# Rebalancing vector, scalar and pool work, and rescheduling the deferred softmax normalisation, in a hand-synchronised macaron block

A Trainium2 kernel in raw Bass, reviewed for correctness before it was run.

## The reference

~~~python
import numpy as np
import jax
import jax.numpy as jnp
def _softmax(x, axis=-1):
    return jax.nn.softmax(x, axis=axis)
def _gelu(x):
    return jax.nn.gelu(x, approximate=True)
def _silu(x):
    return jax.nn.silu(x)
def _sigmoid(x):
    return jax.nn.sigmoid(x)
def _layernorm(x, axis=-1, eps=1e-05):
    m = jnp.mean(x, axis=axis, keepdims=True)
    v = jnp.var(x, axis=axis, keepdims=True)
    return (x - m) / jnp.sqrt(v + eps)
def _scatter_add(tgt, idx, src, axis=0):
    return tgt.at[idx].add(src)
def _segment_sum(src, seg, n):
    return jax.ops.segment_sum(src, seg, n)
kernel_name = 'mk_macaron_d1_jaxref_r4_631313'
def setup_inputs(seed: int=0):
    np.random.seed(seed)
    _w = jnp.asarray
    def _L0_attn_setup():
        import jax, jax.numpy as jnp
        import numpy as np
        B, T, C, H = (2, 512, 256, 16)
        HS = C // H
        def _rope_cos_sin(t, hs):
            pos = jnp.arange(t, dtype=jnp.float32)[:, None]
            i = jnp.arange(1, hs // 2 + 1, dtype=jnp.float32)[None]
            theta = 1.0 / 10000.0 ** (2.0 * (i - 1.0) / hs)
            ang = pos * theta
            return (jnp.cos(ang), jnp.sin(ang))
        def _apply_rope(u, cos, sin):
            u2 = u.reshape(*u.shape[:-1], HS // 2, 2)
            x0, x1 = (u2[..., 0], u2[..., 1])
            c = cos[None, None]
            s = sin[None, None]
            r0 = x0 * c - x1 * s
            r1 = x0 * s + x1 * c
            return jnp.stack([r0, r1], axis=-1).reshape(u.shape)
        key = jax.random.key(seed)
        ks = jax.random.split(key, 5)
        return {'x': jax.random.normal(ks[0], (B, T, C), dtype=jnp.float32), 'W_qkv': jax.random.normal(ks[1], (C, 3 * C), dtype=jnp.float32) * 0.02, 'b_qkv': jax.random.normal(ks[2], (3 * C,), dtype=jnp.float32) * 0.02, 'W_proj': jax.random.normal(ks[3], (C, C), dtype=jnp.float32) * 0.02, 'b_proj': jax.random.normal(ks[4], (C,), dtype=jnp.float32) * 0.02}
    _L0_attn_in = _L0_attn_setup()
    def _L0_ffn_setup():
        import jax, jax.numpy as jnp
        import numpy as np
        DIM = 256
        def _reference_tuple_inner(x, W_r, W_k, W_v, mu_r, mu_k):
            B, T, C = x.shape
            x_prev = jnp.concatenate([jnp.zeros((B, 1, C), x.dtype), x[:, :-1, :]], axis=1)
            xr = mu_r * x + (1.0 - mu_r) * x_prev
            xk = mu_k * x + (1.0 - mu_k) * x_prev
            r = jax.nn.sigmoid(jnp.einsum('btc,dc->btd', xr, W_r))
            k = jnp.einsum('btc,dc->btd', xk, W_k)
            k_act = jnp.square(jax.nn.relu(k))
            out = r * jnp.einsum('btc,dc->btd', k_act, W_v)
            new_state = x[:, -1, :]
            return (out, new_state)
        key = jax.random.key(seed)
        ks = jax.random.split(key, 6)
        B, T, C = (8, 512, DIM)
        x = jax.random.normal(ks[0], (B, T, C), dtype=jnp.float32)
        s = 1.0 / np.sqrt(C)
        W_r = jax.random.uniform(ks[1], (C, C), jnp.float32, -s, s)
        W_k = jax.random.uniform(ks[2], (C, C), jnp.float32, -s, s)
        W_v = jax.random.uniform(ks[3], (C, C), jnp.float32, -s, s)
        mu_r = jax.random.uniform(ks[4], (C,), jnp.float32)
        mu_k = jax.random.uniform(ks[5], (C,), jnp.float32)
        return {'x': x, 'W_r': W_r, 'W_k': W_k, 'W_v': W_v, 'mu_r': mu_r, 'mu_k': mu_k}
    _L0_ffn_in = _L0_ffn_setup()
    _d = {'L0_attn_x': _L0_attn_in['x'], 'L0_attn_W_qkv': _L0_attn_in['W_qkv'], 'L0_attn_b_qkv': _L0_attn_in['b_qkv'], 'L0_attn_W_proj': _L0_attn_in['W_proj'], 'L0_attn_b_proj': _L0_attn_in['b_proj'], 'L0_ffn_W_r': _L0_ffn_in['W_r'], 'L0_ffn_W_k': _L0_ffn_in['W_k'], 'L0_ffn_W_v': _L0_ffn_in['W_v'], 'L0_ffn_mu_r': _L0_ffn_in['mu_r'], 'L0_ffn_mu_k': _L0_ffn_in['mu_k']}
    _x0 = _d['L0_attn_x']
    _d['L0_attn_x'] = jax.random.normal(jax.random.fold_in(jax.random.key(seed), 1), (16, 1024, 256), dtype=_x0.dtype)
    del _x0
    return _d
def reference(L0_attn_x, L0_attn_W_qkv, L0_attn_b_qkv, L0_attn_W_proj, L0_attn_b_proj, L0_ffn_W_r, L0_ffn_W_k, L0_ffn_W_v, L0_ffn_mu_r, L0_ffn_mu_k):
    def _L0_attn_ref(x, W_qkv, b_qkv, W_proj, b_proj):
        import jax, jax.numpy as jnp
        import numpy as np
        B, T, C, H = (2, 512, 256, 16)
        HS = C // H
        def _rope_cos_sin(t, hs):
            pos = jnp.arange(t, dtype=jnp.float32)[:, None]
            i = jnp.arange(1, hs // 2 + 1, dtype=jnp.float32)[None]
            theta = 1.0 / 10000.0 ** (2.0 * (i - 1.0) / hs)
            ang = pos * theta
            return (jnp.cos(ang), jnp.sin(ang))
        def _apply_rope(u, cos, sin):
            u2 = u.reshape(*u.shape[:-1], HS // 2, 2)
            x0, x1 = (u2[..., 0], u2[..., 1])
            c = cos[None, None]
            s = sin[None, None]
            r0 = x0 * c - x1 * s
            r1 = x0 * s + x1 * c
            return jnp.stack([r0, r1], axis=-1).reshape(u.shape)
        b, t, c = x.shape
        qkv = x @ W_qkv + b_qkv
        qkv = qkv.reshape(b, t, H, 3 * HS).transpose(0, 2, 1, 3)
        q, k, v = jnp.split(qkv, 3, axis=-1)
        cos, sin = _rope_cos_sin(t, HS)
        q = _apply_rope(q, cos, sin)
        k = _apply_rope(k, cos, sin)
        att = jnp.einsum('bhqd,bhkd->bhqk', q, k) / jnp.sqrt(jnp.float32(HS))
        causal = jnp.tril(jnp.ones((t, t), dtype=bool))[None, None]
        att = jnp.where(causal, att, jnp.float32(-1000000000.0))
        att = jax.nn.softmax(att, axis=-1)
        y = jnp.einsum('bhqk,bhkd->bhqd', att, v)
        y = y.transpose(0, 2, 1, 3).reshape(b, t, c)
        return y @ W_proj + b_proj
    def _L0_ffn_ref(x, W_r, W_k, W_v, mu_r, mu_k):
        import jax, jax.numpy as jnp
        import numpy as np
        DIM = 256
        def _reference_tuple_inner(x, W_r, W_k, W_v, mu_r, mu_k):
            B, T, C = x.shape
            x_prev = jnp.concatenate([jnp.zeros((B, 1, C), x.dtype), x[:, :-1, :]], axis=1)
            xr = mu_r * x + (1.0 - mu_r) * x_prev
            xk = mu_k * x + (1.0 - mu_k) * x_prev
            r = jax.nn.sigmoid(jnp.einsum('btc,dc->btd', xr, W_r))
            k = jnp.einsum('btc,dc->btd', xk, W_k)
            k_act = jnp.square(jax.nn.relu(k))
            out = r * jnp.einsum('btc,dc->btd', k_act, W_v)
            new_state = x[:, -1, :]
            return (out, new_state)
        return _reference_tuple_inner(x, W_r, W_k, W_v, mu_r, mu_k)[0]
    x = L0_attn_x
    x = x + 0.5 * _L0_ffn_ref(_layernorm(x, axis=-1), L0_ffn_W_r, L0_ffn_W_k, L0_ffn_W_v, L0_ffn_mu_r, L0_ffn_mu_k)
    x = x + _L0_attn_ref(_layernorm(x, axis=-1), L0_attn_W_qkv, L0_attn_b_qkv, L0_attn_W_proj, L0_attn_b_proj)
    x = x + 0.5 * _L0_ffn_ref(_layernorm(x, axis=-1), L0_ffn_W_r, L0_ffn_W_k, L0_ffn_W_v, L0_ffn_mu_r, L0_ffn_mu_k)
    return x
_drawn_inputs = setup_inputs
def setup_inputs(seed=0):
    import zlib
    import numpy as np
    out = dict(_drawn_inputs(seed))
    spreads = {}
    factors = {'L0_attn_W_qkv': 6.229,
     'L0_attn_b_qkv': 8.0,
     'L0_attn_W_proj': 5.011,
     'L0_attn_b_proj': 2.919,
     'L0_ffn_W_r': 3.173,
     'L0_ffn_mu_r': 6.379}
    for name, (base, spread) in spreads.items():
        noise = np.random.default_rng([zlib.crc32(name.encode()), seed]).standard_normal(out[name].shape)
        drawn = base * np.exp(spread * noise) if base else spread * noise
        out[name] = jnp.asarray(drawn.astype(out[name].dtype))
    for name, factor in factors.items():
        out[name] = (out[name] * factor).astype(out[name].dtype)
    return out
~~~

## The kernel before

This version passed the check below.

~~~python
from contextlib import ExitStack
import numpy as np
import concourse.bass as bass
import concourse.mybir as mybir
F32 = mybir.dt.float32
BF16 = mybir.dt.bfloat16
ALU = mybir.AluOpType
ACT = mybir.ActivationFunctionType
P = 128
B, T, C = 16, 1024, 256
H, HS = 16, 16
EPS = 1e-5
CC = C // P
TT = T // P
CH = 256
CT = CH // P
NCH = T // CH
G = 4
NG = H // G
QC = 512
NQC = T // QC
KQ = QC // P
TERMS_Q = (0, 0, 0, 1, 1, 2)
TERMS_K = (0, 1, 2, 0, 1, 0)
NT = len(TERMS_Q)
KR = NT * HS
NP = 3
VW = HS + 1
VPAD = 32 - VW
NEG = -1e30
SCALE = HS ** -0.5
class Event:
    def __init__(self, sem, value):
        self.sem, self.value = sem, value
class Counter:
    def __init__(self, sem):
        self.sem, self.value = sem, 0
    def bump(self, by):
        self.value += by
        return Event(self, self.value)
    def now(self):
        return Event(self, self.value)
class Queue:
    def __init__(self):
        self.ops, self.reached = [], {}
    def wait(self, *events):
        for e in events:
            if e is not None and self.reached.get(e.sem, 0) < e.value:
                self.reached[e.sem] = e.value
                self.ops.append(lambda eng, s=e.sem.sem, v=e.value: eng.wait_ge(s, v))
    def do(self, make, after=(), sig=None, by=1):
        self.wait(*after)
        if sig is None:
            self.ops.append(make)
            return None
        self.ops.append(lambda eng, s=sig.sem: make(eng).then_inc(s, by))
        return sig.bump(by)
    def play(self, eng):
        for op in self.ops:
            op(eng)
def macaron(nc, x, w_r, w_k, w_v, mu_r, mu_k, w_qk, b_qk, w_vv, b_v, w_p, b_p, rope_c, rope_s, out, nb=B):
    ctx = ExitStack()
    with ctx:
        def sb(name, shape, dt=F32):
            return ctx.enter_context(nc.sbuf_tensor(name, shape, dt))
        def counter(name):
            return Counter(ctx.enter_context(nc.semaphore(name)))
        XR = 3
        x_sb = sb("x_sb", [P, XR, TT, C])
        xt_sb = sb("xt_sb", [P, 2, CT, C])
        xn_sb = sb("xn_sb", [P, 2, CC, CH + 1])
        dif_sb = sb("dif_sb", [P, 2, CC, CH])
        xk_sb = sb("xk_sb", [P, 2, CC, CH])
        ka_sb = sb("ka_sb", [P, 2, CC, CH])
        st_sb = sb("st_sb", [P, 2, CT, 6])
        mv_sb = sb("mv_sb", [P, 2, CT, 2])
        rs_sb = sb("rs_sb", [P, 2, CT])
        mhalf_sb = sb("mhalf_sb", [P, CT])
        qb_sb = sb("qb_sb", [P, 2, 2, CH])
        sw_sb = sb("sw_sb", [P, 2, 2, CH])
        part_sb = sb("part_sb", [P, NP, 4, T], BF16)
        v_sb = sb("v_sb", [P, 2, TT, H * VW + VPAD])
        qr_sb = sb("qr_sb", [P, 2, G, T], BF16)
        kr_sb = sb("kr_sb", [P, 2, G, T], BF16)
        pt_sb = sb("pt_sb", [P, 2, G, QC])
        yt_sb = sb("yt_sb", [P, 2, QC])
        den_sb = sb("den_sb", [P, 2, QC])
        yn_sb = sb("yn_sb", [P, NG, T])
        mx_sb = sb("mx_sb", [P, 2, G * TT])
        mres_sb = sb("mres_sb", [P, 2, G * TT])
        mp_sb = sb("mp_sb", [P, 2, NP, G * TT], BF16)
        mt_sb = sb("mt_sb", [P, 2, P], BF16)
        junk_sb = sb("junk_sb", [P, T], BF16)
        wr_sb = sb("wr_sb", [P, CC, C])
        wk_sb = sb("wk_sb", [P, CC, C])
        wv_sb = sb("wv_sb", [P, CC, C])
        wqk_sb = sb("wqk_sb", [P, CC, 2 * C])
        wvv_sb = sb("wvv_sb", [P, CC, C])
        wp_sb = sb("wp_sb", [P, NG, C])
        mur_sb = sb("mur_sb", [P, CC])
        muk_sb = sb("muk_sb", [P, CC])
        bqk_sb = sb("bqk_sb", [P, 4])
        bv_sb = sb("bv_sb", [P, C])
        cos_sb = sb("cos_sb", [P, T])
        sin_sb = sb("sin_sb", [P, T])
        mask_sb = sb("mask_sb", [P, T], BF16)
        id_sb = sb("id_sb", [P, P])
        idb_sb = sb("idb_sb", [P, P], BF16)
        ps_s = ctx.enter_context(nc.psum_tensor("ps_s", [P, 2, QC], F32))
        ps_m = ctx.enter_context(nc.psum_tensor("ps_m", [P, 2, T], F32))
        ps_y = ctx.enter_context(nc.psum_tensor("ps_y", [P, QC], F32))
        ps_d = ctx.enter_context(nc.psum_tensor("ps_d", [P, QC], F32))
        consts = counter("consts")
        x_in = [[counter(f"x_in{r}_{c}") for c in range(NCH)] for r in range(XR)]
        x_out = [[counter(f"x_out{r}_{c}") for c in range(NCH)] for r in range(XR)]
        swapped = [counter("swapped_q"), counter("swapped_k")]
        rows_in = [counter("rows_in0"), counter("rows_in1")]
        mrows_in = [counter("mrows_in0"), counter("mrows_in1")]
        pe_score = counter("pe_score")
        pe_maxs = counter("pe_maxs")
        pe_pv = counter("pe_pv")
        pe_dense = counter("pe_dense")
        act_exp = counter("act_exp")
        act_dense = counter("act_dense")
        dve_max = counter("dve_max")
        dve_dense = counter("dve_dense")
        pool_mask = counter("pool_mask")
        pool_dense = counter("pool_dense")
        setup = counter("setup")
        setup_dve = counter("setup_dve")
        pe, act, dve, pool, sp = (Queue() for _ in range(5))
        def chunked(w):
            return w.rearrange("(c p) n -> p c n", p=P)
        ev_zero = pool.do(lambda e: e.memset(wp_sb[:, :, :], 0.0), sig=setup)
        const_loads = [
            (wr_sb[:, :, :], chunked(w_r)), (wk_sb[:, :, :], chunked(w_k)), (wv_sb[:, :, :], chunked(w_v)),
            (wqk_sb[:, :, :], chunked(w_qk)), (wvv_sb[:, :, :], chunked(w_vv)),
            (mur_sb[:, :], mu_r), (muk_sb[:, :], mu_k), (bqk_sb[:, :], b_qk),
            (bv_sb[:, :], b_v.broadcast_to([P, C])), (cos_sb[:, :], rope_c), (sin_sb[:, :], rope_s),
        ]
        def load_x(b, c):
            r = b % XR
            src = x[b].rearrange("(t p) c -> p t c", p=P)[:, c * CT:(c + 1) * CT, :]
            return sp.do(lambda e: e.dma_start(x_sb[:, r, c * CT:(c + 1) * CT, :], src),
                         after=[x_out[r][c].now()], sig=x_in[r][c], by=16)
        x_ready = {}
        for c in range(NCH):
            x_ready[0, c] = load_x(0, c)
        for dst, src in const_loads:
            sp.do(lambda e, d=dst, s=src: e.dma_start(d, s), sig=consts, by=16)
        sp.wait(ev_zero)
        for g in range(NG):
            for j in range(G):
                h = G * g + j
                sp.do(lambda e, g=g, j=j, h=h: e.dma_start(wp_sb[32 * j:32 * j + HS, g, :], w_p[h * HS:(h + 1) * HS, :]),
                      sig=consts, by=16)
        sp.do(lambda e: e.dma_start(wp_sb[HS:HS + 1, 0, :], b_p), sig=consts, by=16)
        ev_const = consts.now()
        for b in range(1, min(nb, XR)):
            for c in range(NCH):
                x_ready[b, c] = load_x(b, c)
        pool.do(lambda e: e.memset(id_sb[:, :], 0.0), sig=setup)
        pool.do(lambda e: e.memset(idb_sb[:, :], 0.0), sig=setup)
        ev_mz = pool.do(lambda e: e.memset(mask_sb[:, :], 0.0), sig=setup)
        pool.wait(ev_mz)
        for t in (id_sb, idb_sb):
            pool.do(lambda e, t=t: e.affine_select(out=t[:, :], in_=t[:, :], compare_op=ALU.not_equal, fill=1.0,
                                                   base=0, pattern=[[-1, P]], channel_multiplier=1), sig=setup)
        pool.do(lambda e: e.affine_select(out=mask_sb[:, T - P:T], in_=mask_sb[:, T - P:T], compare_op=ALU.is_ge,
                                          fill=NEG, base=0, pattern=[[-1, P]], channel_multiplier=1), sig=setup)
        ev_ones = dve.do(lambda e: e.memset(kr_sb[KR:KR + NP, :, :, :], 1.0), sig=setup_dve)
        pool.do(lambda e: e.memset(mhalf_sb[:, :], -0.5), sig=setup)
        ev_setup = pool.do(lambda e: e.memset(v_sb[:, :, :, :], 1.0), sig=setup)
        ev_wv = dve.do(lambda e: e.tensor_scalar(wv_sb[:, :, :], wv_sb[:, :, :], 0.25, None, ALU.mult),
                       after=[ev_const], sig=setup_dve)
        for q in (pe, act, dve, pool):
            q.wait(ev_const, ev_setup)
        pe.wait(ev_wv)
        free = {}
        def freed(*names):
            return [e for n in names for e in free.get(n, ())]
        def layernorm(b, c, s):
            r = b % XR
            ev = None
            for t in range(CT):
                tile = c * CT + t
                ev = dve.do(lambda e, t=t, tile=tile: e.bn_stats(st_sb[:, s, t, :], x_sb[:, r, tile, :]),
                            after=[x_ready[b, c]], sig=dve_dense)
            for t in range(CT):
                ev2 = dve.do(lambda e, t=t: e.bn_aggr(mv_sb[:, s, t, :], st_sb[:, s, t, :]),
                             after=[ev] + freed(("mv", s)), sig=dve_dense)
            ev = pool.do(lambda e: e.tensor_scalar(rs_sb[:, s, :], mv_sb[:, s, :, 1], EPS, None, ALU.add),
                         after=[ev2] + freed(("mv", s)), sig=pool_dense)
            ev = pool.do(lambda e: e.tensor_tensor(rs_sb[:, s, :], rs_sb[:, s, :], mhalf_sb[:, :], ALU.pow),
                         after=[ev], sig=pool_dense)
            for t in range(CT):
                tile = c * CT + t
                e3 = pool.do(lambda e, t=t, tile=tile: e.tensor_scalar(
                    xt_sb[:, s, t, :], x_sb[:, r, tile, :], mv_sb[:, s, t, 0:1], rs_sb[:, s, t:t + 1],
                    ALU.subtract, ALU.mult), after=[ev] + freed(("xt", s)), sig=pool_dense)
            free["mv", s] = [e3]
            return e3
        def transposed(s, ev_xt, ev_carry=None):
            pe.wait(ev_xt, *freed("ps_d"))
            for cc in range(CC):
                for t in range(CT):
                    last = (cc, t) == (CC - 1, CT - 1)
                    ev = pe.do(lambda e, cc=cc, t=t: e.transpose(
                        ps_d[:, cc * CH + t * P:cc * CH + (t + 1) * P], xt_sb[:, s, t, cc * P:(cc + 1) * P],
                        id_sb[:, :]), sig=pe_dense if last else None)
            free["xt", s] = [ev]
            e2 = act.do(lambda e: e.activation(xn_sb[:, s, :, 1:CH + 1],
                                               ps_d[:, :].rearrange("p (c n) -> p c n", c=CC), ACT.Copy),
                        after=[ev, ev_carry] + freed(("xn", s)), sig=act_dense)
            free["ps_d"] = [e2]
            return e2
        def product(parts, after):
            pe.wait(*after, *freed("ps_d"))
            for n, (cols, pairs) in enumerate(parts):
                for k, (l, r) in enumerate(pairs):
                    last = n == len(parts) - 1 and k == len(pairs) - 1
                    ev = pe.do(lambda e, cols=cols, l=l, r=r, k=k, m=len(pairs): e.matmul(
                        ps_d[:, cols], l, r, start=(k == 0), stop=(k == m - 1)), sig=pe_dense if last else None)
            return ev
        def halves(n):
            return slice(n * CH, (n + 1) * CH)
        def ffn_chunk(b, c, s):
            r = b % XR
            ev_xt = layernorm(b, c, s)
            yield
            src = xn_sb[:, s, :, CH:CH + 1]
            if c == 0:
                ev_carry = pool.do(lambda e: e.memset(xn_sb[:, s, :, 0:1], 0.0), after=freed(("xn", s)), sig=pool_dense)
            else:
                ev_carry = pool.do(lambda e: e.tensor_copy(xn_sb[:, s, :, 0:1], src), after=freed(("xn", s)),
                                   sig=pool_dense)
            ev_xn = transposed(s, ev_xt, ev_carry)
            yield
            cur, prev = xn_sb[:, s, :, 1:CH + 1], xn_sb[:, s, :, 0:CH]
            ev_d = pool.do(lambda e: e.tensor_tensor(dif_sb[:, s, :, :], cur, prev, ALU.subtract),
                           after=[ev_xn, ev_carry] + freed(("dif", s)), sig=pool_dense)
            for dst, mu, name in ((xk_sb, muk_sb, "xk"), (dif_sb, mur_sb, "dif")):
                for cc in range(CC):
                    ev = dve.do(lambda e, cc=cc, dst=dst, mu=mu: e.scalar_tensor_tensor(
                        out=dst[:, s, cc, :], in0=dif_sb[:, s, cc, :], scalar=mu[:, cc:cc + 1],
                        in1=xn_sb[:, s, cc, 0:CH], op0=ALU.mult, op1=ALU.add),
                        after=[ev_d, dve_dense.now()] + freed((name, s)), sig=dve_dense)
                if name == "xk":
                    ev_xk = ev
            ev_xr = ev
            free["xn", s] = [ev_xr, ev_d]
            yield
            ev = product([(halves(m), [(wk_sb[:, cc, m * P:(m + 1) * P], xk_sb[:, s, cc, :]) for cc in range(CC)])
                          for m in range(CC)], [ev_xk])
            free["xk", s] = [ev]
            ev_relu = act.do(lambda e: e.activation(ka_sb[:, s, :, :], ps_d[:, :].rearrange("p (c n) -> p c n", c=CC),
                                                    ACT.Relu), after=[ev] + freed(("ka", s)), sig=act_dense)
            free["ps_d"] = [ev_relu]
            ev_ka = pool.do(lambda e: e.tensor_tensor(ka_sb[:, s, :, :], ka_sb[:, s, :, :], ka_sb[:, s, :, :], ALU.mult),
                            after=[ev_relu], sig=pool_dense)
            yield
            ev = product([(halves(t), [(dif_sb[:, s, cc, t * P:(t + 1) * P], wr_sb[:, cc, :]) for cc in range(CC)])
                          for t in range(CT)], [ev_xr])
            free["dif", s] = [ev]
            ev_th = act.do(lambda e: e.activation(xt_sb[:, s, :, :], ps_d[:, :].rearrange("p (t n) -> p t n", t=CT),
                                                  ACT.Tanh, scale=0.5), after=[ev] + freed(("xt", s)), sig=act_dense)
            free["ps_d"] = [ev_th]
            yield
            ev = product([(halves(t), [(ka_sb[:, s, cc, t * P:(t + 1) * P], wv_sb[:, cc, :]) for cc in range(CC)])
                          for t in range(CT)], [ev_ka])
            free["ka", s] = [ev]
            ev_u = dve.do(lambda e: e.scalar_tensor_tensor(
                out=xt_sb[:, s, :, :], in0=xt_sb[:, s, :, :], scalar=1.0,
                in1=ps_d[:, :].rearrange("p (t n) -> p t n", t=CT), op0=ALU.add, op1=ALU.mult),
                after=[ev, ev_th], sig=dve_dense)
            free["ps_d"] = [ev_u]
            xc = x_sb[:, r, c * CT:(c + 1) * CT, :]
            x_ready[b, c] = pool.do(lambda e: e.tensor_tensor(xc, xc, xt_sb[:, s, :, :], ALU.add),
                                    after=[ev_u, x_ready[b, c]], sig=pool_dense)
            free["xt", s] = [x_ready[b, c]]
            yield
        def qkv_chunk(b, c, s):
            ev_xt = layernorm(b, c, s)
            yield
            ev_xn = transposed(s, ev_xt)
            yield
            qk = []
            for n in range(2):
                ev = product([(halves(m), [(wqk_sb[:, cc, (2 * n + m) * P:(2 * n + m + 1) * P],
                                            xn_sb[:, s, cc, 1:CH + 1]) for cc in range(CC)]) for m in range(2)], [ev_xn])
                for m in range(2):
                    eb = act.do(lambda e, m=m, n=n: e.activation(
                        qb_sb[:, n, m, :], ps_d[:, halves(m)], ACT.Identity, bias=bqk_sb[:, 2 * n + m:2 * n + m + 1]),
                        after=[ev] + freed(("qb", n)), sig=act_dense)
                free["ps_d"] = [eb]
                sp.wait(eb, *freed(("sw", n)))
                for q in range(4):
                    es = sp.do(lambda e, n=n, q=q: e.dma_start(
                        sw_sb[32 * q:32 * q + 32, n, :, :], qb_sb[32 * (q ^ 1):32 * (q ^ 1) + 32, n, :, :]),
                        sig=swapped[n], by=16)
                qk.append((eb, es))
                yield
            ev = product([(halves(t), [(xn_sb[:, s, cc, 1 + t * P:1 + (t + 1) * P], wvv_sb[:, cc, :])
                                       for cc in range(CC)]) for t in range(CT)], [ev_xn])
            free["xn", s] = [ev]
            for t in range(CT):
                dst = v_sb[:, b % 2, c * CT + t, 0:H * VW].rearrange("p (h w) -> p h w", w=VW)[:, :, 0:HS]
                ev2 = dve.do(lambda e, t=t, dst=dst: e.tensor_tensor(
                    dst, ps_d[:, halves(t)].rearrange("p (h d) -> p h d", d=HS),
                    bv_sb[:, :].rearrange("p (h d) -> p h d", d=HS), ALU.add),
                    after=[ev] + freed(("v", b % 2)), sig=dve_dense)
            free["ps_d"] = [ev2]
            v_ready[b] = ev2
            cols = slice(c * CH, (c + 1) * CH)
            for n in range(2):
                eb, es = qk[n]
                cos = cos_sb[:, cols].rearrange("p (o n) -> p o n", o=1).broadcast_to([P, 2, CH])
                sin = sin_sb[:, cols].rearrange("p (o n) -> p o n", o=1).broadcast_to([P, 2, CH])
                q, w = qb_sb[:, n, :, :], sw_sb[:, n, :, :]
                e1 = pool.do(lambda e, q=q, cos=cos: e.tensor_tensor(q, q, cos, ALU.mult), after=[eb, es], sig=pool_dense)
                e2 = dve.do(lambda e, w=w, sin=sin: e.tensor_tensor(w, w, sin, ALU.mult), after=[es], sig=dve_dense)
                yield
                e3 = dve.do(lambda e, q=q, w=w: e.tensor_tensor(q, q, w, ALU.add), after=[e1, e2], sig=dve_dense)
                free["sw", n] = [e3]
                part = [part_sb[:, i, 2 * n:2 * n + 2, cols] for i in range(NP)]
                e4 = act.do(lambda e, q=q, p=part: e.activation(p[0], q, ACT.Copy),
                            after=[e3] + freed("part"), sig=act_dense)
                e5 = pool.do(lambda e, q=q, p=part: e.tensor_tensor(q, q, p[0], ALU.subtract), after=[e4], sig=pool_dense)
                yield
                e6 = act.do(lambda e, q=q, p=part: e.activation(p[1], q, ACT.Copy), after=[e5], sig=act_dense)
                e7 = pool.do(lambda e, q=q, p=part: e.tensor_tensor(p[2], q, p[1], ALU.subtract), after=[e6],
                             sig=pool_dense)
                free["qb", n] = [e7]
                parts_ready[b] = parts_ready.get(b, []) + [e4, e6, e7]
                yield
        def proj_chunk(b, c):
            r = b % XR
            ev = product([(halves(t), [(yn_sb[:, g, (c * CT + t) * P:(c * CT + t + 1) * P], wp_sb[:, g, :])
                                       for g in range(NG)]) for t in range(CT)], y_ready[b])
            free["yn"] = [ev]
            xc = x_sb[:, r, c * CT:(c + 1) * CT, :]
            x_ready[b, c] = dve.do(lambda e: e.tensor_tensor(
                xc, xc, ps_d[:, :].rearrange("p (t n) -> p t n", t=CT), ALU.add),
                after=[ev, x_ready[b, c]], sig=dve_dense)
            free["ps_d"] = [x_ready[b, c]]
            yield
        def before_attention(b):
            for c in range(NCH):
                yield from ffn_chunk(b, c, 0)
            for c in range(NCH):
                yield from qkv_chunk(b, c, 0)
        def after_attention(b):
            for c in range(NCH):
                yield from proj_chunk(b, c)
            for c in range(NCH):
                yield from ffn_chunk(b, c, 1)
                r = b % XR
                dst = out[b].rearrange("(t p) c -> p t c", p=P)[:, c * CT:(c + 1) * CT, :]
                sp.do(lambda e, c=c, r=r, dst=dst: e.dma_start(dst, x_sb[:, r, c * CT:(c + 1) * CT, :]),
                      after=[x_ready[b, c]], sig=x_out[r][c], by=16)
                if b + XR < nb:
                    x_ready[b + XR, c] = load_x(b + XR, c)
        v_ready, parts_ready, y_ready = {}, {}, {}
        rows_ready, mrows_ready = {}, {}
        count = {"score": 0, "maxs": 0, "tick": 0, "y": 0}
        def gather_rows(n):
            b, g = divmod(n, NG)
            slot, m, base = n % 2, g // 2, 64 * (g % 2)
            sp.wait(*parts_ready[b], *freed(("rows", slot)))
            for dst, tile, terms in ((kr_sb, 2 + m, TERMS_K), (qr_sb, m, TERMS_Q)):
                for t, part in enumerate(terms):
                    ev = sp.do(lambda e, dst=dst, tile=tile, t=t, part=part: e.dma_start(
                        dst[t * HS:(t + 1) * HS, slot, :, :], part_sb[base:base + 64, part, tile, :]),
                        sig=rows_in[slot], by=16)
            rows_ready[n] = ev
            if g == NG - 1:
                free["part"] = [ev]
        def max_units(n):
            slot = n % 2
            for i in range(TT):
                for j in range(G):
                    u = count["maxs"]
                    count["maxs"] += 1
                    width = (i + 1) * P
                    pe.wait(rows_ready[n], *freed(("ps_m", u % 2)))
                    for k0 in range(0, width, QC):
                        k1 = min(width, k0 + QC)
                        ev = pe.do(lambda e, u=u, i=i, j=j, k0=k0, k1=k1: e.matmul(
                            ps_m[:, u % 2, k0:k1], qr_sb[0:KR, slot, j, i * P:(i + 1) * P],
                            kr_sb[0:KR, slot, j, k0:k1], start=True, stop=True),
                            sig=pe_maxs if k1 == width else None)
                    e2 = dve.do(lambda e, u=u, i=i, j=j, width=width: e.tensor_tensor_reduce(
                        junk_sb[:, 0:width], ps_m[:, u % 2, 0:width], mask_sb[:, T - width:T], 1.0, -3e38,
                        ALU.add, ALU.max, mx_sb[:, slot, j * TT + i:j * TT + i + 1]),
                        after=[ev, dve_max.now()] + freed(("mx", slot)), sig=dve_max)
                    free["ps_m", u % 2] = [e2]
                    yield
            hi, mid, lo = (mp_sb[:, slot, i, :] for i in range(NP))
            e1 = dve.do(lambda e: e.tensor_scalar(hi, mx_sb[:, slot, :], -1.0, None, ALU.mult),
                        after=[dve_max.now()] + freed(("mp", slot)), sig=dve_max)
            e1 = dve.do(lambda e: e.scalar_tensor_tensor(out=mres_sb[:, slot, :], in0=mx_sb[:, slot, :], scalar=-1.0,
                                                         in1=hi, op0=ALU.mult, op1=ALU.subtract), after=[e1], sig=dve_max)
            free["mx", slot] = [e1]
            e1 = dve.do(lambda e: e.tensor_copy(mid, mres_sb[:, slot, :]), after=[e1], sig=dve_max)
            ev_mp = dve.do(lambda e: e.tensor_tensor(lo, mres_sb[:, slot, :], mid, ALU.subtract), after=[e1], sig=dve_max)
            yield
            nrow = NP * G * TT
            mt_ps = ps_d[:, 0:P // 2].bitcast(BF16)
            ev = pe.do(lambda e: e.transpose(mt_ps[0:nrow, :], mp_sb[:, slot, :, :].rearrange("p i n -> p (i n)"),
                                             idb_sb[:, :]), after=[ev_mp] + freed("ps_d"), sig=pe_dense)
            free["mp", slot] = [ev]
            e2 = act.do(lambda e: e.activation(mt_sb[0:nrow, slot, :], mt_ps[0:nrow, :], ACT.Copy),
                        after=[ev] + freed(("mt", slot)), sig=act_dense)
            free["ps_d"] = [e2]
            for i in range(NP):
                e3 = sp.do(lambda e, i=i: e.dma_start(
                    qr_sb[KR + i:KR + i + 1, slot, :, :].rearrange("o j (i q) -> o (j i) q", q=P),
                    mt_sb[i * G * TT:(i + 1) * G * TT, slot, :]), after=[e2] + freed(("rows", slot)), sig=mrows_in[slot], by=16)
            free["mt", slot] = [e3]
            mrows_ready[n] = e3
            yield
        def normalise(b, g, qc, ev_pv):
            k = count["y"] % 2
            count["y"] += 1
            e1 = act.do(lambda e: e.activation(yt_sb[:, k, :], ps_y[:, :], ACT.Copy), after=[ev_pv] + freed(("yt", k)),
                        sig=act_dense)
            free["ps_y"] = [e1]
            def later():
                e2 = dve.do(lambda e: e.stream_shuffle(den_sb[:, k, :], yt_sb[:, k, :], [HS] * 32),
                            after=[e1] + freed(("den", k)), sig=dve_dense)
                e2 = dve.do(lambda e: e.reciprocal(den_sb[:, k, :], den_sb[:, k, :]), after=[e2], sig=dve_dense)
                e3 = pool.do(lambda e: e.tensor_tensor(yn_sb[:, g, qc * QC:(qc + 1) * QC], yt_sb[:, k, :],
                                                       den_sb[:, k, :], ALU.mult), after=[e2] + freed("yn"), sig=pool_dense)
                free["yt", k] = free["den", k] = [e3]
                y_ready[b] = [e3]
            return later
        def pv(tick):
            b, g, qc, kb, width, buf, ready = tick
            last_kb = KQ * (qc + 1) - 1
            pe.wait(ready, v_ready[b])
            if kb == 0:
                pe.wait(*freed("ps_y"))
            for j in range(G):
                col = (G * g + j) * VW
                ev = pe.do(lambda e, j=j, col=col: e.matmul(
                    ps_y[32 * j:32 * j + 32, QC - width:QC], v_sb[:, b % 2, kb, col:col + 32],
                    pt_sb[:, buf, j, 0:width], start=(kb == 0), stop=(kb == last_kb)),
                    sig=pe_pv if j == G - 1 else None)
            free["pt", buf] = [ev]
            free["v", b % 2] = [ev]
            if kb == last_kb:
                return normalise(b, g, qc, ev)
            return None
        def run(gen, n):
            for _ in range(n):
                if gen is None or next(gen, "end") == "end":
                    return
        def attention_tick(n, qc, kb, before, fill_max, fill_dense):
            b, g = divmod(n, NG)
            slot = n % 2
            buf = count["tick"] % 2
            count["tick"] += 1
            skip = max(0, kb - KQ * qc) * P
            width = QC - skip
            q0 = qc * QC + skip
            later = None
            evs = []
            for j in range(G):
                u = count["score"]
                count["score"] += 1
                ev = pe.do(lambda e, j=j, u=u: e.matmul(
                    ps_s[:, u % 2, 0:width], kr_sb[0:KR + NP, slot, j, kb * P:(kb + 1) * P],
                    qr_sb[0:KR + NP, slot, j, q0:q0 + width], start=True, stop=True),
                    after=[rows_ready[n], mrows_ready[n]] + freed(("ps_s", u % 2)), sig=pe_score)
                e2 = act.do(lambda e, j=j, u=u: e.activation(pt_sb[:, buf, j, 0:width], ps_s[:, u % 2, 0:width],
                                                             ACT.Exp, scale=SCALE),
                            after=[ev] + freed(("pt", buf)), sig=act_exp)
                free["ps_s", u % 2] = [e2]
                if j == 1:
                    fill_max(0)
                if j == 2:
                    if before is not None:
                        later = pv(before)
                    fill_dense()
            free["rows", slot] = [ev]
            ready = e2
            if kb >= KQ * qc:
                diag = pt_sb[:, buf, :, 0:P]
                ready = pool.do(lambda e: e.affine_select(out=diag, in_=diag, compare_op=ALU.is_ge, fill=0.0, base=0,
                                                          pattern=[[0, G], [1, P]], channel_multiplier=-1),
                                after=[e2], sig=pool_mask)
            fill_max(1)
            return (b, g, qc, kb, width, buf, ready), later
        run(before_attention(0), 10 ** 6)
        gather_rows(0)
        run(max_units(0), 10 ** 6)
        n_groups = nb * NG
        ticks = [(qc, kb) for qc in range(NQC) for kb in range(KQ * (qc + 1))]
        NTK = len(ticks)
        before, later = None, None
        for b in range(nb):
            pre = before_attention(b + 1) if b + 1 < nb else None
            post = after_attention(b - 1) if b > 0 else None
            n_pre, n_post = NCH * 6 + NCH * 9, NCH + NCH * 6
            done_pre = done_post = 0
            for g in range(NG):
                n = b * NG + g
                nxt = None
                for k, (qc, kb) in enumerate(ticks):
                    at = g * NTK + k
                    if k == 1 and n + 1 < n_groups:
                        nxt = max_units(n + 1)
                    def fill_max(half, k=k, nxt=None):
                        pass
                    want = 0 if nxt is None else -(-(G * TT) * min(k, NTK - 3) // (NTK - 3))
                    state = {"nxt": nxt, "k": k}
                    def fill_max(half, k=k, nxt=nxt):
                        if nxt is None:
                            return
                        if k <= NTK - 3:
                            lo, hi = (G * TT * (k - 1)) // (NTK - 3), (G * TT * k) // (NTK - 3)
                            mid = (lo + hi) // 2
                            run(nxt, (mid - lo) if half == 0 else (hi - mid))
                        elif k == NTK - 2:
                            run(nxt, 1)
                    def fill_dense(at=at):
                        nonlocal done_pre, done_post
                        goal = min(at + 1, NCH) + max(0, min(NCH * 6, NCH * 6 * (at + 1 - NCH) // (NG * NTK - 2 - NCH)))
                        run(post, goal - done_post)
                        done_post = goal
                        half = (NG - 2) * NTK
                        goal = NCH * 6 * min(at + 1, half) // half
                        if at + 1 > half:
                            goal += min(NCH * 9, NCH * 9 * (at + 1 - half) // (NTK - 1))
                        run(pre, goal - done_pre)
                        done_pre = goal
                    if k == 0 and n + 1 < n_groups:
                        if g == NG - 1:
                            run(pre, 10 ** 6)
                        gather_rows(n + 1)
                    tick, nl = attention_tick(n, qc, kb, before, fill_max, fill_dense)
                    if later is not None:
                        later()
                    before, later = tick, nl
                if nxt is not None:
                    run(nxt, 10 ** 6)
            run(post, 10 ** 6)
            run(pre, 10 ** 6)
        later2 = pv(before)
        if later is not None:
            later()
        later2()
        run(after_attention(nb - 1), 10 ** 6)
        for r in range(XR):
            for c in range(NCH):
                sp.wait(x_out[r][c].now())
        block = ctx.enter_context(nc.Block())
        @block.tensor
        def _(eng):
            pe.play(eng)
        @block.scalar
        def _(eng):
            act.play(eng)
        @block.vector
        def _(eng):
            dve.play(eng)
        @block.gpsimd
        def _(eng):
            pool.play(eng)
        @block.sync
        def _(eng):
            sp.play(eng)
def rope_tables():
    pos = np.arange(T, dtype=np.float32)[:, None]
    i = np.arange(1, HS // 2 + 1, dtype=np.float32)[None]
    theta = (np.float32(1.0) / np.float32(10000.0) ** (np.float32(2.0) * (i - np.float32(1.0)) / np.float32(HS))).astype(np.float32)
    ang = (pos * theta).astype(np.float32)
    cos, sin = np.cos(ang).T, np.sin(ang).T
    signed = np.stack([-sin, sin])
    cos = np.broadcast_to(cos[None, None, :, None, :], (2, 2, HS // 2, G, T))
    signed = np.broadcast_to(signed[None, :, :, None, :], (2, 2, HS // 2, G, T))
    return (np.ascontiguousarray(cos.reshape(P, T), dtype=np.float32),
            np.ascontiguousarray(signed.reshape(P, T), dtype=np.float32))
def kernel(L0_attn_x, L0_attn_W_qkv, L0_attn_b_qkv, L0_attn_W_proj, L0_attn_b_proj, L0_ffn_W_r, L0_ffn_W_k,
           L0_ffn_W_v, L0_ffn_mu_r, L0_ffn_mu_k):
    import concourse.bacc as bacc
    from concourse.bass_utils import run_bass_kernel_spmd
    x = np.ascontiguousarray(L0_attn_x)
    w = np.asarray(L0_attn_W_qkv).reshape(C, 2, 2, G, 3, HS // 2, 2)
    bq = np.asarray(L0_attn_b_qkv).reshape(2, 2, G, 3, HS // 2, 2)
    w_qk = w[:, :, :, :, 0:2].transpose(0, 4, 1, 2, 6, 5, 3).reshape(C, 2 * C)
    b_qk = bq[:, :, :, 0:2].transpose(3, 0, 1, 5, 4, 2).reshape(4, P).T
    w_v = np.asarray(L0_attn_W_qkv).reshape(C, H, 3, HS)[:, :, 2].reshape(C, C)
    b_v = np.asarray(L0_attn_b_qkv).reshape(H, 3, HS)[:, 2].reshape(1, C)
    rope_c, rope_s = rope_tables()
    arrays = {
        "x": x,
        "w_r": np.asarray(L0_ffn_W_r).T, "w_k": np.asarray(L0_ffn_W_k).T, "w_v": np.asarray(L0_ffn_W_v).T,
        "mu_r": np.asarray(L0_ffn_mu_r).reshape(CC, P).T, "mu_k": np.asarray(L0_ffn_mu_k).reshape(CC, P).T,
        "w_qk": w_qk, "b_qk": b_qk, "w_vv": w_v, "b_v": b_v,
        "w_p": np.asarray(L0_attn_W_proj), "b_p": np.asarray(L0_attn_b_proj).reshape(1, C),
        "rope_c": rope_c, "rope_s": rope_s,
    }
    arrays = {n: np.ascontiguousarray(a) for n, a in arrays.items()}
    nc = bacc.Bacc("TRN2", target_bir_lowering=False, num_devices=1)
    aps = {n: nc.dram_tensor(n, a.shape, mybir.dt.from_np(a.dtype), kind="ExternalInput").ap() for n, a in arrays.items()}
    out = nc.dram_tensor("out", x.shape, mybir.dt.from_np(x.dtype), kind="ExternalOutput").ap()
    macaron(nc, out=out, nb=x.shape[0], **aps)
    r = run_bass_kernel_spmd(nc, [arrays], core_ids=[0])
    return r.results[0]["out"]
~~~

## The change

The change takes load off the pool engine: the layernorm scaling moves to the vector engine and the squared ReLU moves to the scalar engine. The masked row-max now writes its elementwise result back over its own PSUM scores, so the scratch tile and the wait it forced between consecutive reductions both go away. The softmax denominator work becomes a generator that emits the reciprocal in four pieces over several attention ticks, so that it does not block the vector queue. The projection and second FFN of the previous batch start three ticks later to match.

~~~diff
--- before.py
+++ after.py
@@ -89,9 +89,8 @@
         mx_sb = sb("mx_sb", [P, 2, G * TT])
         mres_sb = sb("mres_sb", [P, 2, G * TT])
         mp_sb = sb("mp_sb", [P, 2, NP, G * TT], BF16)
         mt_sb = sb("mt_sb", [P, 2, P], BF16)
-        junk_sb = sb("junk_sb", [P, T], BF16)
         wr_sb = sb("wr_sb", [P, CC, C])
         wk_sb = sb("wk_sb", [P, CC, C])
         wv_sb = sb("wv_sb", [P, CC, C])
         wqk_sb = sb("wqk_sb", [P, CC, 2 * C])
@@ -194,11 +193,11 @@
             ev = pool.do(lambda e: e.tensor_tensor(rs_sb[:, s, :], rs_sb[:, s, :], mhalf_sb[:, :], ALU.pow),
                          after=[ev], sig=pool_dense)
             for t in range(CT):
                 tile = c * CT + t
-                e3 = pool.do(lambda e, t=t, tile=tile: e.tensor_scalar(
+                e3 = dve.do(lambda e, t=t, tile=tile: e.tensor_scalar(
                     xt_sb[:, s, t, :], x_sb[:, r, tile, :], mv_sb[:, s, t, 0:1], rs_sb[:, s, t:t + 1],
-                    ALU.subtract, ALU.mult), after=[ev] + freed(("xt", s)), sig=pool_dense)
+                    ALU.subtract, ALU.mult), after=[ev] + freed(("xt", s)), sig=dve_dense)
             free["mv", s] = [e3]
             return e3
         def transposed(s, ev_xt, ev_carry=None):
             pe.wait(ev_xt, *freed("ps_d"))
@@ -255,11 +254,11 @@
             free["xk", s] = [ev]
             ev_relu = act.do(lambda e: e.activation(ka_sb[:, s, :, :], ps_d[:, :].rearrange("p (c n) -> p c n", c=CC),
                                                     ACT.Relu), after=[ev] + freed(("ka", s)), sig=act_dense)
             free["ps_d"] = [ev_relu]
-            ev_ka = pool.do(lambda e: e.tensor_tensor(ka_sb[:, s, :, :], ka_sb[:, s, :, :], ka_sb[:, s, :, :], ALU.mult),
-                            after=[ev_relu], sig=pool_dense)
-            yield
+            yield
+            ev_ka = act.do(lambda e: e.activation(ka_sb[:, s, :, :], ka_sb[:, s, :, :], ACT.Square),
+                           after=[ev_relu], sig=act_dense)
             ev = product([(halves(t), [(dif_sb[:, s, cc, t * P:(t + 1) * P], wr_sb[:, cc, :]) for cc in range(CC)])
                           for t in range(CT)], [ev_xr])
             free["dif", s] = [ev]
             ev_th = act.do(lambda e: e.activation(xt_sb[:, s, :, :], ps_d[:, :].rearrange("p (t n) -> p t n", t=CT),
@@ -389,11 +388,11 @@
                             ps_m[:, u % 2, k0:k1], qr_sb[0:KR, slot, j, i * P:(i + 1) * P],
                             kr_sb[0:KR, slot, j, k0:k1], start=True, stop=True),
                             sig=pe_maxs if k1 == width else None)
                     e2 = dve.do(lambda e, u=u, i=i, j=j, width=width: e.tensor_tensor_reduce(
-                        junk_sb[:, 0:width], ps_m[:, u % 2, 0:width], mask_sb[:, T - width:T], 1.0, -3e38,
+                        ps_m[:, u % 2, 0:width], ps_m[:, u % 2, 0:width], mask_sb[:, T - width:T], 1.0, -3e38,
                         ALU.add, ALU.max, mx_sb[:, slot, j * TT + i:j * TT + i + 1]),
-                        after=[ev, dve_max.now()] + freed(("mx", slot)), sig=dve_max)
+                        after=[ev] + freed(("mx", slot)), sig=dve_max)
                     free["ps_m", u % 2] = [e2]
                     yield
             hi, mid, lo = (mp_sb[:, slot, i, :] for i in range(NP))
             e1 = dve.do(lambda e: e.tensor_scalar(hi, mx_sb[:, slot, :], -1.0, None, ALU.mult),
@@ -425,16 +424,21 @@
             e1 = act.do(lambda e: e.activation(yt_sb[:, k, :], ps_y[:, :], ACT.Copy), after=[ev_pv] + freed(("yt", k)),
                         sig=act_dense)
             free["ps_y"] = [e1]
             def later():
+                yield
                 e2 = dve.do(lambda e: e.stream_shuffle(den_sb[:, k, :], yt_sb[:, k, :], [HS] * 32),
                             after=[e1] + freed(("den", k)), sig=dve_dense)
-                e2 = dve.do(lambda e: e.reciprocal(den_sb[:, k, :], den_sb[:, k, :]), after=[e2], sig=dve_dense)
+                for piece in range(KQ):
+                    cols = slice(piece * P, (piece + 1) * P)
+                    e2 = dve.do(lambda e, cols=cols: e.reciprocal(den_sb[:, k, cols], den_sb[:, k, cols]), after=[e2],
+                                sig=dve_dense)
+                    yield
                 e3 = pool.do(lambda e: e.tensor_tensor(yn_sb[:, g, qc * QC:(qc + 1) * QC], yt_sb[:, k, :],
                                                        den_sb[:, k, :], ALU.mult), after=[e2] + freed("yn"), sig=pool_dense)
                 free["yt", k] = free["den", k] = [e3]
                 y_ready[b] = [e3]
-            return later
+            return later()
         def pv(tick):
             b, g, qc, kb, width, buf, ready = tick
             last_kb = KQ * (qc + 1) - 1
             pe.wait(ready, v_ready[b])
@@ -524,9 +528,9 @@
                         elif k == NTK - 2:
                             run(nxt, 1)
                     def fill_dense(at=at):
                         nonlocal done_pre, done_post
-                        goal = min(at + 1, NCH) + max(0, min(NCH * 6, NCH * 6 * (at + 1 - NCH) // (NG * NTK - 2 - NCH)))
+                        goal = max(0, min(at - 2, NCH)) + max(0, min(NCH * 6, NCH * 6 * (at - 2 - NCH) // (NG * NTK - 5 - NCH)))
                         run(post, goal - done_post)
                         done_post = goal
                         half = (NG - 2) * NTK
                         goal = NCH * 6 * min(at + 1, half) // half
@@ -538,19 +542,19 @@
                         if g == NG - 1:
                             run(pre, 10 ** 6)
                         gather_rows(n + 1)
                     tick, nl = attention_tick(n, qc, kb, before, fill_max, fill_dense)
-                    if later is not None:
-                        later()
-                    before, later = tick, nl
+                    run(later, 3)
+                    before = tick
+                    if nl is not None:
+                        run(later, 10)
+                        later = nl
                 if nxt is not None:
                     run(nxt, 10 ** 6)
             run(post, 10 ** 6)
             run(pre, 10 ** 6)
-        later2 = pv(before)
-        if later is not None:
-            later()
-        later2()
+        run(later, 10)
+        run(pv(before), 10)
         run(after_attention(nb - 1), 10 ** 6)
         for r in range(XR):
             for c in range(NCH):
                 sp.wait(x_out[r][c].now())
~~~

## The check

The check is the build for the chip, then a run in the instruction-level simulator with its race detector on. The run must end, and the outputs must be finite and agree with the reference within bounds. The ways it can end:

A. it passes
B. a data race: two accesses to the same memory (SBUF, PSUM or DRAM) that nothing orders, a PSUM bank conflict among them
C. a semaphore race: a wait that different increments can meet, or an increment or clear that is not ordered with a wait and can change what the wait sees
D. deadlock or hang: instructions wait on each other for ever, whether the build finds the cycle, the simulator stops, or the run times out
E. NaN or inf turns up in an output or on the way
F. wrong values: finite, but they differ from the reference by more than the check allows
G. a read of memory that was never written or still holds another tile's data, or an access out of bounds
H. the build refuses the kernel: no space, an operand or instruction that the hardware rules do not allow, or a check of the builder such as low-precision accumulation
I. the chip stops the program with an error

## The review, before the run

**Projection against normalisation (`yn_sb`, single-buffered).** This is the riskiest place, because `y_ready`, `free["yn"]`, `free["yt", k]` and `free["den", k]` are now set later in emission order.
- The generator needs six `next` calls: an empty step, shuffle plus piece 0, pieces 1 to 3, then the pool multiply. It gets three per tick, starting the tick after `later = nl`.
- The last normalise of batch b-1 is created in tick 0 of batch b. Its multiply is emitted at the end of tick 2, which sets the final `y_ready[b-1]`.
- The new goal is 0 at `at=2` and 1 at `at=3`, so `proj_chunk(b-1, 0)` is emitted after that.
- The four projections are emitted at `at` = 3, 4, 5 and 6. The FFN term is clamped to 0 while `at - 2 - NCH` is at most 0.
- The first `yn_sb` overwrite of batch b comes from the normalise created in tick 4. It takes steps 1 to 3 after tick 5 and steps 4 to 6 after tick 6.
- `fill_dense()` runs inside `attention_tick`, before `run(later, 3)`. So projection 3 sets `free["yn"]` before the multiply reads `freed("yn")`. There is no slack here, but the order is correct.

**`yt_sb` and `den_sb`, two slots.** Normalises are created at k=0 and k=4 and finish at k=2 and k=6. Slot k is reused two normalises later, after its generator has set the free events. `run(later, 10)` also drains the old generator before replacement. At the end, `run(pv(before), 10)` exceeds six steps. `run` handles `None` and exhausted generators.

**In-place row-max on `ps_m`.**
- PE waits `freed(("ps_m", u % 2))` before writing, and DVE waits the PE event `ev`.
- Each half of `ps_m` is 1024 fp32, exactly two banks, so PE on u+1 uses other banks than DVE on u.
- The output is fp32 in PSUM, with one PSUM input and one SBUF input, which the PSUM page of the Trainium skill permits. DVE writes leave the written-bits alone, and every matmul here uses `start=True`.
- The dropped `dve_max.now()` protected `junk_sb`, which has no other use. The `mx_sb` columns are disjoint. The following `hi` operation still waits `dve_max.now()`, and slot reuse waits `freed(("mx", slot))`.

**Layernorm scaling on DVE.**
- The instruction waits the pool `pow` event, which itself follows `bn_aggr`. DVE already waited `x_ready` at `bn_stats`.
- `free["mv", s] = [e3]` is now a DVE event. Both the next `bn_aggr` and the pool's next write of `rs_sb` wait on it.
- `xt_sb` reuse waits either the PE transpose or the pool residual add, through `freed(("xt", s))`.
- The later in-place write of `x_sb` follows `ev_u`, a later DVE instruction. For the qkv read it follows the projection matmuls.
- `st_sb` reuse is ordered, because `e3` waits a pool event that follows `bn_aggr`.

**Square on ACT.** It waits `ev_relu`, signals `act_dense` from the scalar queue, and the `wv` product waits `ev_ka`. The next ReLU waits the PE event in `free["ka", s]`. The yield was moved, not added, so a chunk still has six steps. No `ps_d` use straddles a yield.

**Semaphores and deadlock.** Each changed counter is still incremented by one engine only (`dve_dense` by DVE, `act_dense` by ACT). `dve_dense` reaches about 180 per batch, 2880 in total. Every wait names an event emitted earlier, and each queue plays in emission order, so the dependency graph has no cycle.

**Closures and numerics.** `cols` is bound as a default, and `k`, `g`, `qc` and `b` belong to each `normalise` call. The arithmetic is unchanged in fp32: the same subtract and multiply, a square, and the same reciprocal in four disjoint column ranges. SBUF use falls.

Least trusted: the zero-slack tick arithmetic at `at=3` and `at=6`, then the in-place PSUM reduction. Both close on the lines quoted.

Chances: A 90, B 4, C 1, D 1, E 0.5, F 1.5, G 0.5, H 1, I 0.5.

Forecast: A.

## The result

The version passed the check.

## An earlier try

An earlier version of this change read memory that it had not written, or went out of bounds:

~~~text
RuntimeError: Attempt to read data for sbuf tensor yn_sb (id: 25) accessed memory that's uninitialized
~~~

From that version to this one:

~~~diff
--- before.py
+++ after.py
@@ -529,7 +529,7 @@
                             run(nxt, 1)
                     def fill_dense(at=at):
                         nonlocal done_pre, done_post
-                        goal = min(at + 1, NCH) + max(0, min(NCH * 6, NCH * 6 * (at + 1 - NCH) // (NG * NTK - 2 - NCH)))
+                        goal = max(0, min(at - 2, NCH)) + max(0, min(NCH * 6, NCH * 6 * (at - 2 - NCH) // (NG * NTK - 5 - NCH)))
                         run(post, goal - done_post)
                         done_post = goal
                         half = (NG - 2) * NTK
@@ -543,7 +543,7 @@
                             run(pre, 10 ** 6)
                         gather_rows(n + 1)
                     tick, nl = attention_tick(n, qc, kb, before, fill_max, fill_dense)
-                    run(later, 2)
+                    run(later, 3)
                     before = tick
                     if nl is not None:
                         run(later, 10)
~~~

## Which parts matter

Each of these was run through the same check:

- the change without its part at lines 93 to 93 (from `junk_sb = sb("junk_sb", [P, T], BF16)`) of the kernel before: passed the check
- the change without its part at lines 198 to 262 (from `e3 = pool.do(lambda e, t=t, tile=tile: e.tensor_scalar(`) of the kernel before: passed the check

## Why

The two places that matter most are the deferred normalisation and the in-place row-max.

**When `yn_sb` is complete.** `product` in `proj_chunk` waits on whatever `y_ready[b]` holds when Python emits it. That key already exists from earlier normalises. A projection emitted too early therefore raises no error at emission and waits on an older pool event.

The last normalise of every batch but the final one (group 3, `qc=1`) is created in tick 0 of the next batch. Its generator takes six `next` calls, and the sixth emits the pool multiply. With `run(later, 3)` the calls fall in ticks 1 and 2, so the multiply is emitted at the end of tick 2. The new goal, `max(0, min(at - 2, NCH))`, emits projections 0 to 3 at `at` = 3, 4, 5 and 6. Projections 2 and 3 are the only ones that read columns 512 to 1023, and both come after that multiply.

The earlier try decides this point. It had `run(later, 2)` and `min(at + 1, NCH)`. By count, its multiply came at the end of tick 3, while projections 2 and 3 came at `at` = 2 and 3, inside `attention_tick` and ahead of `run`. The `y_ready` event they waited on was the `qc=0` multiply of group 3. For the first batch the `qc=1` columns of group 3 had never been written, which fits the message about `yn_sb`. By the same count the later start alone would have cured it, and three steps alone would not: projection 2 at `at=2` still precedes the end of tick 2. Neither half was run separately.

**Overwriting `yn_sb`.** The next batch's first multiply is created in tick 4 and emitted at the end of tick 6. It writes columns 0 to 511 of group 0, which projections 0 and 1 read at `at` = 3 and 4. It waits on `freed("yn")`, which by then holds projection 3's event. Columns 512 to 1023 are next written after tick 12.

**In-place row-max.** The PE waits on `freed(("ps_m", u % 2))`, so unit u's matmul follows the reduction of u-2. The reduction of u then waits on `ev`. Units u and u-1 use different halves of `ps_m`, each of two whole banks. This is why `dve_max.now()` could go: it had ordered successive writes of the one `junk_sb` tile. Dropping the wait while still writing `junk_sb` would leave consecutive writes with no semaphore between them (not run). The `mx_sb` columns are disjoint, and `hi` still waits on `dve_max.now()`.

**Layernorm and square.** The scaling on the vector engine waits on the pool's `pow`. The next writer of `rs_sb` waits on `free["mv", s]`, now a `dve_dense` event. The pool's later write of `x_sb` waits on `ev_u`, which comes after the scaling in the vector queue. The square waits on `ev_relu`, and the `wv_sb` product waits on `ev_ka`. The version without this part also passed, so the rest does not depend on it.

**What is not settled.** The run that kept the `junk_sb` declaration passed, which shows only that the declaration is harmless. No run isolates the in-place reduction or the split reciprocal. No run shows a speed gain.

## On a chip

A simulator pass does not show that this reduction may overwrite its own PSUM input on silicon. The PSUM page of the Trainium skill allows VectorE fp32 writes and one PSUM tensor input, but nothing shown measures `tensor_tensor_reduce` with output and input at the same PSUM addresses.

## The review in hindsight

The forecast was right. The deciding step was placing the projections against the multiply in emission order: "Its multiply is emitted at the end of tick 2", with projections at `at` = 3 to 6. The earlier try failed in the same buffer, so "the riskiest place" was well chosen.

One detail is overstated: "the zero-slack tick arithmetic at `at=3` and `at=6`". Projections 0 and 1 read only columns 0 to 511, which were finished during the previous batch's last group. The late columns are first read by projection 2 at `at=5`, two ticks after the earliest safe one. The overwrite emitted in tick 6 touches only columns that projections 0 and 1 read at `at` = 3 and 4, so that end has two ticks to spare as well. Splitting the column slices by `qc` would have shown this. The conclusion does not change.

## What to carry to other kernels

When a generator defers a producer in a hand-synchronised kernel, count the step at which its instruction is emitted and compare that with every place that looks up its event. A lookup made too early can return an older event without an error, and the consumer can then read unwritten or stale columns, which fits the earlier try's error. Do the count per column range, because one buffer can be ready in part. When a wait is removed together with a scratch tile, name what that wait ordered and find what orders the new destination.
